# A change to a kernel

A Trainium2 kernel in Tile for eight cores. Each change is traced through the code before it is run; then its result is given, and at the end why.

## The inputs

From the reference program:

~~~python
kernel_name = 'mk_sandwich_d1_jaxref_r8_0d89ff'
~~~

The reference program's inputs, by name, type and shape, before any split over the cores:

~~~text
L0_attn_x: bfloat16 [16, 256, 128]
L0_attn_w_qkv: bfloat16 [128, 384]
L0_attn_w_out: bfloat16 [128, 128]
L0_attn_b_out: bfloat16 [128]
L0_ffn_ln1_w: bfloat16 [2, 128]
L0_ffn_ln1_b: bfloat16 [2, 128]
L0_ffn_ln2_w: bfloat16 [2, 128]
L0_ffn_ln2_b: bfloat16 [2, 128]
L0_ffn_wq: bfloat16 [2, 128, 128]
L0_ffn_wk: bfloat16 [2, 128, 128]
L0_ffn_wv: bfloat16 [2, 128, 128]
L0_ffn_wo: bfloat16 [2, 128, 128]
L0_ffn_bq: bfloat16 [2, 128]
L0_ffn_bk: bfloat16 [2, 128]
L0_ffn_bv: bfloat16 [2, 128]
L0_ffn_bo: bfloat16 [2, 128]
L0_ffn_gate_w: bfloat16 [2, 128, 8]
L0_ffn_gate_b: bfloat16 [2, 8]
L0_ffn_e_w1: bfloat16 [2, 8, 128, 512]
L0_ffn_e_b1: bfloat16 [2, 8, 512]
L0_ffn_e_w2: bfloat16 [2, 8, 512, 128]
L0_ffn_e_b2: bfloat16 [2, 8, 128]
~~~

## The kernel

This version passes the check below. Parts that the changes do not touch are left out, as marked.

~~~python
import concourse.bass as bass
from concourse import mybir
ACT = mybir.ActivationFunctionType
ALU = mybir.AluOpType
AX = mybir.AxisListType
F32 = mybir.dt.float32
BF = mybir.dt.bfloat16
U32 = mybir.dt.uint32
ENG = mybir.EngineType
T = 256
D = 128
NE = 8
SCALE = 8.0 ** -0.5
SHIFT = 56.0
NEG = -1e30
R_LO = 1e-36
R_HI = 1e33
BIG = 1e15
EPS = 1e-5
EPS2 = EPS * EPS / (1.0 + EPS)
EARLY = ((0, 48.0), (4, 32.0), (16, 16.0), (32, 0.0))
RUN = {0: 128, 1: 224, 2: 288}
NCOL = {"A": 320, "T": 320, "X": 512}
LAT = {"PE": 0.2, "V": 0.14, "A": 0.2, "P": 0.08, "Q": 0.0}
TABLE = 1.28
HANDICAP = {
    "chosen": 0.21,
    "gelu": 2.2,
    "late": 0.5,
    "send": 0.43,
    ("acc", 0): 0.14,
    ("acc", 1): 0.09,
    ("exp_stream", 0, 0): 0.29,
    ("exp_stream", 0, 1): 0.49,
    ("exp_stream", 0, 2): 1.19,
    ("exp_stream", 1, 0): 0.4,
    ("exp_stream", 1, 1): 0.32,
    ("exp_stream", 1, 2): 0.04,
    ("gate", 0, 0): 0.05,
    ("gate", 1, 0): 0.06,
    ("gate", 1, 1): 0.14,
    ("layer", 0, 0, 0): 0.13,
    ("layer", 0, 0, 1): 0.19,
    ("layer", 1, 0, 0): 0.05,
    ("layer", 1, 0, 1): 0.08,
    ("layer", 1, 1, 0): 0.06,
    ("score_stream", 0, 1): 0.23,
    ("score_stream", 1, 1): 0.08,
    ("score_stream", 1, 2): 0.11,
    ("seq", 0, 1): 0.25,
    ("seq", 1, 0): 0.09,
    ("seq", 1, 1): 0.18,
    ("value_stream", 1, 1): 0.05,
    ("value_stream", 1, 2): 0.19,
}
class Event:
    def __init__(self, time=None):
        self.time = time
class Slots:
    def __init__(self, n):
        self.freed = [0.0] * n
    @property
    def time(self):
        return self.freed[0] if self.freed else None
    def take(self):
        self.freed.pop(0)
    def free(self, t):
        self.freed.append(t)
        self.freed.sort()
class Order:
    def __init__(self):
        self.streams = []
        self.busy = {}
        self.table = "exp"
        self.warm = None
    def add(self, stream, key, t=0.0):
        self.streams.append([HANDICAP.get(key, 0.0), t, stream, next(stream)])
    def run(self):
        while self.streams:
            best = None
            for s in self.streams:
# ... lines 82 to 84 left out
                if None in times:
                    continue
                start = self.busy.get(eng, 0.0)
                if table and table != self.table:
                    start += TABLE
                start = max([start, s[1] if at is None else at] + times)
                if best is None or start + s[0] < best[0]:
                    best = start + s[0], start, s, eng, table
# ... lines 93 to 95 left out
            if eng == "PE" and self.warm:
                for _ in range(int((start - self.busy.get("PE", 0.9) - 0.1) / 0.107)):
                    self.warm()
            self.table = table or self.table
            self.busy[eng] = start + dur
            s[1] = start + dur + LAT[eng]
            try:
                s[3] = s[2].send(s[1])
            except StopIteration:
                self.streams.remove(s)
def input_shard_spec():
    cores = ("core_a", "core_b", "hbm")
    return {
        "L0_attn_x": (cores, None, None),
        "L0_ffn_e_w1": (None, cores, None, None),
        "L0_ffn_e_b1": (None, cores, None),
    }
def kernel(tc, ins, outs):
# ... lines 114 to 116 left out
    with tc.sbuf_pool(name="const", bufs=1) as cp, \
# ... lines 118 to 122 left out
        ident = cp.tile([128, 128], BF, name="ident")
# ... lines 124 to 126 left out
        def load(name, shape, src, dt=BF):
            t = cp.tile(shape, dt, name=name)
            nc.sync.dma_start(out=t[:], in_=src)
            return t
# ... lines 131 to 134 left out
        rows2 = cp.tile([4, D], BF, name="rows2")
# ... lines 136 to 139 left out
        rows1 = cp.tile([6, D], BF, name="rows1")
        for i, n in enumerate(("ln1_w", "ln1_b", "bv")):
            nc.sync.dma_start(out=rows1[2 * i:2 * i + 2, :], in_=g(n)[:, :])
        wl = cp.tile([128, 2, 4, D], BF, name="wl")
# ... lines 144 to 146 left out
        brow = cp.tile([128, 5, D], BF, name="brow")
        nc.vector.memset(brow[:], 0.0)
        nc.sync.dma_start(out=brow[0:1, 0, :], in_=ins["L0_attn_b_out"][:].unsqueeze(0))
        bqrow = load("bqrow", [1, 2, D], g("bq")[:, :].unsqueeze(0))
        borow = load("borow", [1, 2, D], g("bo")[:, :].unsqueeze(0))
# ... lines 152 to 155 left out
        for l in range(2):
            w2.append(cp.tile([128, NE, 4, D], BF, name=f"w2_{l}"))
            for e0 in range(0, NE, 2):
                nc.sync.dma_start(out=w2[l][:, e0:e0 + 2], in_=g("e_w2")[l, e0:e0 + 2].rearrange("e (p c) d -> p e c d", c=4))
        S_ = slice
        flat = lambda t: t.rearrange("p a b -> p (a b)")
        pmt = lambda shape, dt, name: psM.tile(shape, dt, name=name, tag="m")
        kept = {}
        def keep(name, shape, dt):
            if name not in kept:
                kept[name] = rp.tile(shape, dt, name=name)
            return kept[name]
        cols2 = cp.tile([128, 4], F32, name="cols2")
        cols2b = cp.tile([128, 4], BF, name="cols2b")
        cols1 = cp.tile([128, 6], F32, name="cols1")
        cols1b = cp.tile([128, 6], BF, name="cols1b")
        wf = cp.tile([128, 2, 3, D], BF, name="wf")
        bvc = cp.tile([128, 2], BF, name="bvc")
        w1f = cp.tile([128, NE, 2, 512], BF, name="w1f")
        gwf = cp.tile([128, NE], BF, name="gwf")
        gws = cp.tile([128, NE], F32, name="gws")
        mine = cp.tile([128, 2, 512], BF, name="mine")
        mhalf = cp.tile([128, 2], F32, name="mhalf")
        stats = cp.tile([128, 2, 4, 9], F32, name="stats")
        rcall = cp.tile([128, 6, 32], F32, name="rcall")
        jmask = cp.tile([128, 4, 4, 32], BF, name="jmask")
        ri = cp.tile([128, 4, 32], BF, name="ri")
        cm = cp.tile([128, 4, 32], BF, name="cm")
        cm0 = cp.tile([128, 4, 32], BF, name="cm0")
        cm1 = cp.tile([128, 2, 32], BF, name="cm1")
        e0 = cp.tile([128, 128], BF, name="e0")
        identr = cp.tile([128, 128], BF, name="identr")
        e127 = cp.tile([1, 128], BF, name="e127")
        vblk_t = [cp.tile([128, 32, 36], BF, name=f"vblk{s}") for s in range(2)]
        vblk = [t[:].rearrange("p (i g) c -> p i g c", i=8) for t in vblk_t]
        hTm = [cp.tile([128, T], BF, name=f"hTm{s}") for s in range(2)]
        hsum = [cp.tile([128, 2], F32, name=f"hsum{s}") for s in range(2)]
        econ = cp.tile([128, 2], F32, name="econ")
        oner = cp.tile([1, 128], F32, name="oner")
        ones = cp.tile([128, 128], BF, name="ones")
        flag = cp.tile([128, 16], F32, name="flag")
        flags = cp.tile([128, 8, 16], F32, name="flags")
        causal = cp.tile([128, 4, 4, 32], BF, name="causal")
        sel = cp.tile([128, 4, 32], BF, name="sel")
        iot = cp.tile([128, 2, NE], F32, name="iot")
        b2r = cp.tile([128, NE, D], BF, name="b2r")
        po_bank = psP.tile([128, 512], F32, name="po")
        def warm():
            nc.tensor.matmul(po_bank[:, 384:512], ident[:], ident[:], start=True, stop=True, skip_group_check=True)
        def network(exact):
            order = Order()
            order.warm = None if exact else warm
            m_slot, s_slot, po_slot, gt_slot = Slots(3), Slots(2), Slots(1), Slots(8)
            ev = {}
            for key in (("exps", 0), ("exps", 1), ("acc", -1)):
                ev[key] = Event(0.0)
            if exact:
                for key in ("wf", "brow", "gwf", "gws", "w1f"):
                    ev[key,] = Event(0.0)
            def event(*key):
                return ev.setdefault(key, Event())
            def moments(src, kind, s, h, mv):
                st = stats[:, kind, 2 * s + h, :]
                yield "V", 0.2, None, ()
                nc.vector.bn_stats(st[:, 0:6], src)
                t = yield "V", 0.08, None, ()
                nc.vector.bn_aggr(mv[:], st)
                return t
            def rsqrt(out, var):
                nc.gpsimd.tensor_tensor(out, var, mhalf[:, 0:1], op=ALU.pow)
            def normalize(src, tag, s, h, kind=0, dt=BF):
                mv = wp.tile([128, 2], F32, name="mv", tag="mv" + tag)
                rs = wp.tile([128, 1], F32, name="rs", tag="rs" + tag)
                cen = wp.tile([128, D], dt, name="cen", tag="cen" + tag)
                t0 = yield from moments(src, kind, s, h, mv)
                t = yield "P", 0.51, None, ()
                rsqrt(rs[:], mv[:, 1:2])
                yield "V", 0.18, t0, ()
                nc.vector.tensor_scalar(cen[:], src, mv[:, 0:1], None, op0=ALU.subtract)
                return cen, rs, mv, t
            def scaled(cen, rs, tag, at, mul=None):
                xh = wp.tile([128, D], BF, name="nrm", tag="nrm" + tag)
                yield "V", 0.17, at, ()
                if mul is None:
                    nc.vector.tensor_scalar(xh[:], cen[:], rs[:], None, op0=ALU.mult)
                else:
                    nc.vector.tensor_scalar(xh[:], cen[:], rs[:], mul, op0=ALU.mult, op1=ALU.mult)
                return xh
            def transposed(xh, tag, out=None, accum=None, finite=False):
                yield "PE", 0.22, None, (m_slot,)
                m_slot.take()
                p = pmt([128, 128], BF, "pT")
                nc.tensor.transpose(p[:], xh, ident[:])
                h = wp.tile([128, 128], BF, name="hT", tag="hT" + tag)[:] if out is None else out
                m_slot.free((yield "V", 0.14, None, ()))
                if finite:
                    nc.vector.tensor_scalar(h, p[:], BIG, -BIG, op0=ALU.min, op1=ALU.max)
                elif accum is None:
                    nc.vector.tensor_copy(h, p[0:h.shape[0], :])
                else:
                    nc.vector.tensor_scalar(h, p[0:h.shape[0], :], 1.0, None, op0=ALU.mult, op1=ALU.add, accum_out=accum)
                return h
            qk = {}
            RS = [S_(32 * q, 32 * q + 32) for q in range(4)]
            def keys_queries(s, h, a, hT, wq, wk, wv, bq, evs):
                tg = f"{s}{h}"
                yield "PE", 0.33 if bq is None else 0.43, None, (m_slot,) + evs
                m_slot.take()
                pqk = pmt([128, 2, 128], F32, "pqk")
# ... lines 265 to 268 left out
                qkT = wp.tile([128, 2, 128], BF, name="qkT", tag="qkT" + tg)
                kb = wp.tile([128, 4, 4, 32], BF, name="kb", tag="kb" + tg)
# ... lines 271 to 281 left out
                m_slot.take()
                pv = pmt([128, 4, 32], F32, "pv")
                wvj = wv.rearrange("d (g j f) -> d j g f", j=4, f=8)
                for i in range(4):
                    for j in range(4):
                        nc.tensor.matmul(pv[32 * j:32 * j + 32, i, :], hT[:, 32 * i:32 * i + 32], wvj[:, j],
                                         start=True, stop=True, skip_group_check=True)
                vc = wp.tile([128, 4, 4, 8], BF, name="vc", tag="vc" + tg)
                m_slot.free((yield "V", 0.2, None, ()))
                nc.vector.tensor_copy(vc[:].rearrange("p i g f -> p (i g f)"), flat(pv[:]))
                t = yield "P", 0.92, None, ((event("pv", s, 1, a - 1),) if a else ())
                for j in range(4):
                    r = S_(32 * j, 32 * j + 32)
                    nc.gpsimd.tensor_copy(vblk[s][r, 4 * h:4 * h + 4, :, 8 * j:8 * j + 8], vc[r])
                event("v", s, h, a).time = t
            mT = {}
            def row_max(s, h, a):
                mx = wp.tile([128, 2, 16], F32, name="rmx", tag="rmx")
                for hk in range(h + 1):
                    for q in range(4):
                        yield "PE", 1.0, None, (m_slot,) + (() if hk == h else (event("kq", s, 0, a),))
                        m_slot.take()
                        ps = pmt([128, 512], F32, "psm")
# ... lines 305 to 314 left out
                mb = wp.tile([128, 2, 4, 32], BF, name="rmb", tag="rmb")
# ... lines 316 to 324 left out
                mT[s, h] = wp.tile([128, 2, 128], BF, name="rmT", tag=f"rmT{s}{h}")
                m_slot.free((yield "V", 0.3, None, ()))
                nc.vector.tensor_copy(mT[s, h][:], p[:])
            def less_max(d, q, s, h, c0):
                for k in range(2 if exact else 0):
                    nc.tensor.matmul(d, flat(sel[RS[q]]), mT[s, h][RS[q], k, c0:128], start=False, stop=k == 1,
                                     skip_group_check=True)
            tiles, pes = {}, {}
            UNITS = [("A", 0), ("A", 1), ("T", 0), ("X", 0), ("T", 1), ("X", 1)]
            def score_stream(s, a):
                for kind, p in UNITS:
# ... lines 336 to 339 left out
                    ps = psA.tile([128, 2, 512], F32, name="ps", tag="S")
                    both = [(ps[:, z, :], 2 * p + z) for z in range(2)]
                    last = not exact
                    if kind == "X":
                        for i in range(4):
                            for d, q in both:
                                d = d[:, 128 * i:128 * i + 128]
                                nc.tensor.matmul(d, flat(kb[RS[q], i]), qT[RS[q], :], start=True, stop=last, skip_group_check=True)
                                less_max(d, q, s, 1, 0)
                    else:
                        for d, q in both:
                            nc.tensor.matmul(d[:, 0:128], flat(ri[RS[q]]), flat((cm if hq else cm0)[RS[q]]), start=True, stop=False,
                                             skip_group_check=True)
                        for i in range(4):
# ... lines 354 to 366 left out
            def exp_stream(s, a):
                for kind, p in UNITS:
                    n = NCOL[kind]
                    t = yield "A:exp", 0.06 + 2 * n * 0.833e-3, None, (event("s", s, kind, p, a), event("exps", a))
                    pe = wp.tile([128, 2, n], BF, name="pe" + kind, tag="pe" + kind, bufs=4)
                    nc.scalar.activation(pe[:], tiles[s, kind, p][:, :, 0:n], ACT.Exp, bias=0.0 if exact else -SHIFT, scale=SCALE)
                    pes[s, kind, p] = pe
                    s_slot.free(t)
                    event("e", s, kind, p, a).time = t
            pos = {}
            def value_stream(s, a):
                for h in range(2):
                    for p in range(2):
# ... lines 380 to 389 left out
                        for z in range(2):
                            q = 2 * p + z
                            for i in range(4 * h + 4):
                                for c in range(4):
# ... lines 394 to 396 left out
                                    if k < 0:
                                        m = pes[s, "X", p][:, z, 128 * i + 32 * c:][:, 0:32]
                                    else:
                                        c0 = 32 * k if k == c else RUN[k] + 32 * (c - k - 1)
                                        m = pes[s, "A" if h == 0 else "T", p][:, z, c0:c0 + 32]
                                    nc.tensor.matmul(po[32 * c:32 * c + 32, h, q, :], m, vblk[s][:, i, q, :],
                                                     start=(i == 0), stop=(k == c), skip_group_check=True)
                    event("pv", s, h, a).time = t
            def project(s, h, a, wo, brow_ap, evs):
                yield "V", 0.17, None, (event("pv", s, h, a),)
                po = pos[s][:, h]
                rc = rcall[:, 2 * a + s, 16 * h:16 * h + 16].rearrange("p (g j) -> p g j", j=4)
                nc.vector.reciprocal(rc, po[:, :, 32:36])
                o = wp.tile([128, 4, 4, 8], BF, name="o", tag=f"o{s}{h}")
# ... lines 411 to 422 left out
                return pj
            def columns(rows, n, f, bf, at):
                yield "PE", 0.15, None, (m_slot, Event(at))
                m_slot.take()
                pt = pmt([128, n], BF, "pt")
                nc.tensor.transpose(pt[:], rows[:], ident[0:n, 0:n])
                t = yield "V", 0.16, None, ()
                nc.vector.tensor_copy(f[:], pt[:])
                nc.vector.tensor_copy(bf[:], pt[:])
                m_slot.free(t)
            def prepare():
                yield from columns(rows1, 6, cols1, cols1b, 6.4)
                for l in range(2):
                    yield "V", 0.24, None, (Event(8.0),)
                    nc.vector.tensor_scalar(wf[:, l].rearrange("p a d -> p (a d)"), wl[:, l, 0:3, :].rearrange("p a d -> p (a d)"),
                                            cols1[:, l:l + 1], None, op0=ALU.mult)
                yield "PE", 0.4, None, (m_slot,)
                m_slot.take()
                pb = pmt([128, 2], F32, "pb")
                for l in range(2):
                    nc.tensor.matmul(pb[:, l:l + 1], wl[:, l, 2, :], cols1b[:, 2 + l:3 + l], start=True, stop=True)
                t = yield "V", 0.08, None, ()
                nc.vector.tensor_tensor(bvc[:], pb[:], cols1[:, 4:6], op=ALU.add)
                m_slot.free(t)
                event("wf").time = t
                yield "PE", 0.6, None, (m_slot,)
                m_slot.take()
                pb = pmt([1, 4, D], F32, "pb")
                for l in range(2):
                    nc.tensor.matmul(pb[:, l, :], bvc[:, l:l + 1], wl[:, l, 3, :], start=True, stop=True)
                    nc.tensor.matmul(pb[:, 2 + l, :], cols1b[:, 2 + l:3 + l], wl[:, l, 0, :], start=True, stop=True)
                t = yield "V", 0.7, None, ()
                nc.vector.tensor_tensor(brow[0:1, 1:3], pb[:, 0:2, :], borow[:], op=ALU.add)
                nc.vector.tensor_tensor(brow[0:1, 3:5], pb[:, 2:4, :], bqrow[:], op=ALU.add)
                m_slot.free(t)
                event("brow").time = t
            def experts():
                yield from columns(rows2, 4, cols2, cols2b, 4.0)
                m = []
                for l in range(2):
                    m.append(cp.tile([128, 128], BF, name=f"mfold{l}"))
                    yield "V", 0.24, None, (event("identr"),)
                    nc.vector.tensor_scalar(m[l][:], identr[:], cols2[:, l:l + 1], None, op0=ALU.mult)
                    nc.vector.tensor_copy(m[l][:, 127:128], cols2b[:, 2 + l:3 + l])
                for l in range(2):
                    yield "PE", 0.53, None, (m_slot, Event(5.0))
                    m_slot.take()
                    pw = pmt([128, 512], F32, "pw")
                    nc.tensor.matmul(pw[:], e127[:], b1own[:, l, :], start=True, stop=False)
                    yield "PE", 0.53, order.busy["PE"], ()
                    nc.tensor.matmul(pw[:], m[l][:], w1own[:, l, :], start=False, stop=True)
                    t = yield "A", 0.48, None, ()
                    nc.scalar.copy(mine[:, l, :], pw[:])
                    m_slot.free(t)
                yield "P", 2.3, None, ()
                with tc.collective(replica_groups=[list(range(8))], shared_outs=[w1f[:]], sems=1) as cc:
                    (recv,) = cc.sems
                    cc.remote_dma_broadcast_einops(w1f[:].rearrange("p e l f -> p e (l f)"), mine[:].rearrange("p l f -> p (l f)"),
                                                   remote_sem=recv, repeat="R p f -> S p R f")
                    cc.wait_inc(recv, 16, acquire=[w1f[:]])
                event("w1f").time = order.busy["P"]
                yield "PE", 0.2, None, (m_slot, Event(10.0))
                m_slot.take()
                pg = pmt([128, NE], F32, "pgw")
                nc.tensor.matmul(pg[:], m[0][:], gw[:, 0, :], start=True, stop=False)
                nc.tensor.matmul(pg[:], e127[:], gbrow[:, 0, :], start=False, stop=True)
                t = yield "V", 0.1, None, ()
                nc.vector.tensor_copy(gwf[:], pg[:])
                m_slot.free(t)
                event("gwf").time = t
                yield "PE", 0.2, None, (m_slot,)
                m_slot.take()
                pg = pmt([128, NE], F32, "pgs")
                nc.tensor.matmul(pg[:], m[1][:], gw[:, 1, :], start=True, stop=False)
                nc.tensor.matmul(pg[:], e127[:], gbrow[:, 1, :], start=False, stop=True)
                t = yield "V", 0.1, None, ()
                nc.vector.tensor_scalar(gws[:], pg[:], 1.0 / T, None, op0=ALU.mult)
                m_slot.free(t)
                event("gws").time = t
            def top2(wa, wb, va, vb_, p, n, meanwhile=None):
                d = wp.tile([p, n], F32, name="d", tag=f"d{p}")
                yield "V", 0.08, None, ()
                nc.vector.tensor_tensor(d[:], vb_, va, op=ALU.subtract)
                ex = wp.tile([p, n], F32, name="ex", tag=f"ex{p}")
                t = yield "P", 0.35 + 0.16 * n, None, ()
                if meanwhile:
                    order.add(meanwhile, "chosen", t - 0.6)
                nc.gpsimd.tensor_tensor(ex[:], econ[0:p, 0:n], d[:], op=ALU.pow)
                dn = wp.tile([p, n], F32, name="dn", tag=f"dn{p}")
                yield "V", 0.07, None, ()
                nc.vector.tensor_scalar(dn[:], ex[:], 1.0, None, op0=ALU.add)
                yield "V", 0.08, None, ()
                nc.vector.reciprocal(wa, dn[:])
                yield "V", 0.07, None, ()
                nc.vector.tensor_tensor(wb, ex[:], wa, op=ALU.mult)
            def token_gate(s):
                hT = hTm[s]
                yield "PE", 0.2, None, (m_slot, event("hm", s, 0, 0), event("hm", s, 1, 0), event("gwf"))
                m_slot.take()
                pg = pmt([128, 2, NE], F32, "pg")
                for b in range(2):
                    nc.tensor.matmul(pg[:, b, :], hT[:, 128 * b:128 * b + 128], gwf[:], start=True, stop=True)
                lg = wp.tile([128, 2, NE], F32, name="lg", tag="lg")
                m_slot.free((yield "V", 0.1, None, ()))
                nc.vector.tensor_copy(lg[:], pg[:])
                mx = wp.tile([128, 2, 8], F32, name="mx", tag="mx")
                ix = wp.tile([128, 2, 8], U32, name="ix", tag="ix")
                yield "V", 0.16, None, ()
                for b in range(2):
                    nc.vector.max(mx[:, b, :], lg[:, b, :])
                ww = wp.tile([128, 2, 2], F32, name="ww", tag="ww")
                xf = wp.tile([128, 2, 2], F32, name="xf", tag="xf")
                eq = [wp.tile([128, 2, NE], F32, name="eq", tag=f"eq{k}") for k in range(2)]
                def chosen():
                    yield "V", 0.16, None, ()
                    for b in range(2):
                        nc.vector.max_index(ix[:, b, :], mx[:, b, :], lg[:, b, :])
                    yield "V", 0.08, None, ()
                    nc.vector.tensor_copy(xf[:], ix[:, :, 0:2])
                    t = yield "V", 0.18, None, ()
                    for k in range(2):
                        nc.vector.tensor_tensor(eq[k][:], iot[:], xf[:, :, k:k + 1].broadcast_to([128, 2, NE]), op=ALU.is_equal)
                    event("eq", s).time = t
                yield from top2(ww[:, :, 0], ww[:, :, 1], mx[:, :, 0], mx[:, :, 1], 128, 2, chosen())
                cw = wp.tile([128, 2, NE], F32, name="cw", tag=f"cw{s}")
                yield "V", 0.18, None, (event("eq", s),)
                for k in range(2):
                    nc.vector.tensor_tensor(eq[k][:], eq[k][:], ww[:, :, k:k + 1].broadcast_to([128, 2, NE]), op=ALU.mult)
                t = yield "V", 0.1, None, ()
                nc.vector.tensor_tensor(cw[:], eq[0][:], eq[1][:], op=ALU.add)
                yield "V", 0.08, None, ()
                cwb = wp.tile([128, 2, NE], BF, name="cwb", tag="cwb")
                nc.vector.tensor_copy(cwb[:], cw[:])
                res["cw", s] = cw
                event("cw", s).time = t
                yield "PE", 0.3, None, (m_slot,)
                m_slot.take()
                pt = pmt([NE, 2, 128], BF, "pcw")
                for b in range(2):
                    nc.tensor.transpose(pt[:, b, :], cwb[:, b, :], ident[:])
                cwT = wp.tile([NE, 2, 128], BF, name="cwT", tag="cwT")
                m_slot.free((yield "V", 0.2, None, ()))
                nc.vector.tensor_copy(cwT[:], pt[:])
                yield "PE", 0.3, None, (m_slot,)
                m_slot.take()
                pb = pmt([128, 2, D], F32, "pb2")
                for b in range(2):
                    nc.tensor.matmul(pb[:, b, :], cwT[:, b, :], b2e[:], start=True, stop=True)
                t = yield "V", 0.4, None, (event("u", s, 0, 0), event("u", s, 1, 0))
                ub = wp.tile([128, 2, D], F32, name="ub", tag=f"ub{s}")
                for b in range(2):
                    nc.vector.tensor_tensor(ub[:, b, :], pb[:, b, :], res["u", s, b], op=ALU.add)
                    res["u", s, b] = ub[:, b, :]
                m_slot.free(t)
                event("ub", s).time = t
            gts = {}
            def up_stream(jobs):
                for n, (s, w1e, evs) in enumerate(jobs):
                    gt_ev = event("gt", n)
                    dur = 0.13 if n > 2 else 0.215
                    t = yield "PE", dur, None, evs + [s_slot, gt_slot]
                    s_slot.take()
                    gt_slot.take()
                    pu = psA.tile([128, 4, T], F32, name="pu", tag="S")
                    gt = wp.tile([128, 4, T], BF, name="gt", tag="gt", bufs=8)
                    w = w1e()
                    for c in range(4):
                        if c:
                            t = yield "PE", dur, order.busy["PE"], ()
                        nc.tensor.matmul(pu[:, c, :], w(c), hTm[s][:], start=True, stop=True)
                    order.add(gelu(gt, pu, gt_ev, n == 2 * NE - 1), "gelu", t)
                    gts[n] = gt
            def gelu(gt, pu, gt_ev, last):
                t = yield "A:gelu", 0.91, None, ()
                nc.scalar.activation(gt[:], pu[:], ACT.Gelu)
                s_slot.free(t)
                gt_ev.time = t
                if last:
                    event("exps", 2).time = t
            def down_stream(jobs):
                for n, (s, w2e, weights, evs, done) in enumerate(jobs):
                    dur = 0.27 if n > 2 else 0.45
                    yield "PE", dur, None, [event("gt", n), m_slot]
                    m_slot.take()
# ... lines 607 to 610 left out
                    for b in range(2):
                        if b:
                            t = yield "PE", dur, order.busy["PE"], ()
                        for c in range(4):
                            nc.tensor.matmul(py[:, b, 0:D], gt[:, c, 128 * b:128 * b + 128], w(c), start=(c == 0),
                                             stop=(c == 3))
                    gt_slot.free(t - LAT["PE"])
                    order.add(accumulate(s, py, weights, evs + [event("acc", n - 1)], done, event("acc", n)),
                              ("acc", s), t)
            def accumulate(s, py, weights, evs, done, acc_ev):
                for b in range(2):
                    t = yield "V", 0.27, None, evs if b == 0 else ()
                    if b == 0:
                        acc = wp.tile([128, 2, D], F32, name="acc", tag=f"acc{s}")
                    nc.vector.scalar_tensor_tensor(acc[:, b, :], py[:, b, 0:D], weights(b), res["u", s, b],
                                                   op0=ALU.mult, op1=ALU.add)
                    res["u", s, b] = acc[:, b, :]
                    if done:
                        event("u", s, b, done).time = t
                m_slot.free(t)
                acc_ev.time = t - LAT["V"]
            def token_jobs(s):
                ups, downs = [], []
                for e in range(NE):
                    ups.append((s, lambda e=e: (lambda c: w1f[:, e, 0, c::4]), [event("hm", s, 0, 0), event("hm", s, 1, 0), event("w1f")]))
                    downs.append((s, lambda e=e: (lambda c: w2[0][:, e, c, :]), lambda b, e=e: res["cw", s][:, b, e:e + 1],
                                  [event("cw", s)] + ([event("ub", s)] if e == NE - 1 else []), 1 if e == NE - 1 else 0))
                return ups, downs
            def seq_gate(s):
                yield "PE", 0.25, None, (m_slot, event("hm", s, 0, 1), event("hm", s, 1, 1), event("gws"))
                m_slot.take()
                pl = pmt([1, NE], F32, "pl")
                for h in range(2):
                    nc.tensor.matmul(pl[:], hsum[s][:, h:h + 1], gws[:], start=(h == 0), stop=(h == 1))
                mx = wp.tile([1, 8], F32, name="smx", tag="smx")
                ix = wp.tile([1, 8], U32, name="six", tag=f"six{s}")
                yield "V", 0.08, None, ()
                nc.vector.max(mx[:], pl[:])
                t = yield "V", 0.08, None, ()
                nc.vector.max_index(ix[:], mx[:], pl[:])
                m_slot.free(t)
                res["ix", s] = ix
                event("ix", s).time = t
                pk = wp.tile([1, 2], F32, name="pk", tag="pk")
                yield from top2(pk[:, 0:1], pk[:, 1:2], mx[:, 0:1], mx[:, 1:2], 1, 1)
                yield "PE", 0.15, None, (m_slot,)
                m_slot.take()
                pp = pmt([128, 2], F32, "pp")
                nc.tensor.matmul(pp[:], oner[:], pk[:], start=True, stop=True)
                pks = wp.tile([128, 2], F32, name="pks", tag=f"pks{s}")
                t = yield "V", 0.08, None, ()
                m_slot.free(t)
                nc.vector.tensor_copy(pks[:], pp[:])
                res["pks", s] = pks
                event("pks", s).time = t
            def seq_moe(s, h):
                if h == 0:
                    t = yield "PE", 0.9, None, (event("ix", s), event("e", 1, "X", 1, 2))
                    _, res["e", s] = nc.values_load_multi_w_load_instructions(res["ix", s][0:1, 0:2], engines=[ENG.PE],
                                                                              min_val=0, max_val=NE - 1)
                    event("e", s).time = t - LAT["PE"]
                w1c = w1f[:].rearrange("d e l (p c) -> d l c e p", c=4)
                for k in range(2):
                    for c in range(4):
                        if k == c == 0:
                            yield "PE", 0.137, None, (s_slot, gt_slot, event("e", s))
                            s_slot.take()
                            gt_slot.take()
                            pu = psA.tile([128, 8, 128], F32, name="pu", tag="S")
                            gt = wp.tile([128, 8, 128], BF, name="gt", tag="gt", bufs=8)
                        elif c % 2 == 0:
                            t = yield "PE", 0.137, order.busy["PE"], ()
                        e = res["e", s][k]
                        nc.tensor.matmul(pu[:, 4 * k + c, :], w1c[:, 1, c, bass.ds(e, 1), :].rearrange("d a p -> d (a p)"),
                                         hTm[s][:, 128 * h:128 * h + 128], start=True, stop=True)
                t = yield "A:gelu", 0.91, None, ()
                nc.scalar.activation(gt[:], pu[:], ACT.Gelu)
                s_slot.free(t)
                for k, e in enumerate(res["e", s]):
                    for c in range(4):
                        if k == c == 0:
                            yield "PE", 0.137, t, (m_slot,)
                            m_slot.take()
                            py = pmt([128, 2, D], F32, "py")
                        elif c % 2 == 0:
                            t = yield "PE", 0.137 if c == 0 else 0.21, order.busy["PE"], ()
                        nc.tensor.matmul(py[:, k, :], gt[:, 4 * k + c, :],
                                         w2[1][:, bass.ds(e, 1), c, :].rearrange("p a d -> p (a d)"), start=(c == 0), stop=False)
                    nc.tensor.matmul(py[:, k, :], e0[:], b2r[:, bass.ds(e, 1), :].rearrange("p a d -> p (a d)"), start=False, stop=True)
                gt_slot.free(t)
                for k in range(2):
                    t = yield "V", 0.27, None, (event("pks", s), event("u", s, h, 2))
                    acc = wp.tile([128, D], F32, name="acc", tag=f"sacc{s}{h}")
                    nc.vector.scalar_tensor_tensor(acc[:], py[:, k, :], res["pks", s][:, k:k + 1], res["u", s, h],
                                                   op0=ALU.mult, op1=ALU.add)
                    res["u", s, h] = acc[:]
                m_slot.free(t)
                event("u", s, h, 3).time = t
            res = {}
            def half(s, h):
                tg = f"{s}{h}"
                yield "V", 0.0, None, (Event((2.3, 3.1)[s]),)
                cen, rs, mv, t = yield from normalize(xb[s][:, h, :], tg, s, h)
                xh = yield from scaled(cen, rs, tg, t)
                hT = yield from transposed(xh[:], tg)
                yield from keys_queries(s, h, 0, hT, wqkv[:, 0:128], wqkv[:, 128:256], wqkv[:, 256:384], None, ())
                pj = yield from project(s, h, 0, w_out[:], brow[:, 0, :], (Event(9.0),))
                pjs = wp.tile([128, D], F32, name="pjs", tag="pjs" + tg)
                m_slot.free((yield "V", 0.2, None, ()))
                nc.vector.tensor_copy(pjs[:], pj[:])
                mv = wp.tile([128, 2], F32, name="mva", tag="mva" + tg)
                rs = wp.tile([128, 1], F32, name="rsa", tag="rsa" + tg)
# ... lines 723 to 729 left out
                xh = yield from scaled(cen, rc, tg, t, (1.0 + EPS) ** -0.5)
                order.add(late(s, h, xs, cen, mv, rs, mu), "late", t)
                hT = yield from transposed(xh[:], tg)
                order.add(layer(s, h, 0, hT), ("layer", s, h, 0), order.busy["V"] + LAT["V"])
            def layer(s, h, l, hT):
                tg = f"{s}{h}"
                if l:
                    order.warm = warm
                yield from keys_queries(s, h, 1 + l, hT, wf[:, l, 0, :], wf[:, l, 1, :], wf[:, l, 2, :], brow[:, 3 + l, :],
                                        (event("wf"), event("brow")))
                pj = yield from project(s, h, 1 + l, wl[:, l, 3, :], brow[:, 1 + l, :], (event("brow"),))
                u2 = keep(f"u{l}_{tg}", [128, D], F32)
                t = yield "V", 0.21, None, (event("x1", s, h),)
                nc.vector.tensor_tensor(u2[:], pj[:], res["u", s, h], op=ALU.add)
                m_slot.free(t)
                res["u", s, h] = u2[:]
                event("u", s, h, 2 * l).time = t
                cen, rs, mv, t = yield from normalize(u2[:], tg, s, h)
                xh = yield from scaled(cen, rs, tg, t)
                yield from transposed(xh[:], tg, hTm[s][0:127, 128 * h:128 * h + 128], hsum[s][0:127, h:h + 1] if l else None)
                event("hm", s, h, l).time = order.busy["V"] + LAT["V"]
                if l == 0:
                    yield "V", 0.0, None, (event("u", s, h, 1),)
                    cen, rs, mv, t = yield from normalize(res["u", s, h], tg, s, h)
                    xh = yield from scaled(cen, rs, tg, t)
                    hT = yield from transposed(xh[:], tg)
                    order.add(layer(s, h, 1, hT), ("layer", s, h, 1), order.busy["V"] + LAT["V"])
                    return
                yield "V", 0.0, None, (event("u", s, h, 3),)
# ... lines 759 to 763 left out
            def late(s, h, xs, xc, mv, rs, mu):
                tg = f"{s}{h}"
                ve = wp.tile([128, 1], F32, name="vel", tag="vel" + tg)
                ru = wp.tile([128, 1], F32, name="ru", tag="ru" + tg)
                off = wp.tile([128, 1], F32, name="off", tag="off" + tg)
# ... lines 769 to 778 left out
                res["u", s, h], res["x1", s, h] = u[:], x1[:]
                event("x1", s, h).time = t
            def send(s):
                need = [event("y", s, 0), event("y", s, 1)]
                if not exact:
                    need.append(event("bad"))
                yield "P", 0.6, None, need
                every = [keep(f"every{s}{h}", [128, 8, D], BF) for h in range(2)]
                pieces = [(every[h], kept[f"y{s}{h}"]) for h in range(2)]
                if not exact and "flags" not in res:
                    res["flags"] = True
                    pieces.append((flags, flag))
                with tc.collective(replica_groups=[list(range(8))], shared_outs=[t[:] for t, _ in pieces], sems=len(pieces)) as cc:
                    for sem, (t, mine) in zip(cc.sems, pieces):
                        cc.remote_dma_broadcast_einops(t[:], mine[:], remote_sem=sem, repeat="R p f -> S p R f")
                    for sem, (t, mine) in zip(cc.sems, pieces):
                        cc.wait_inc(sem, 16, acquire=[t[:]])
                for h in range(2):
                    nc.sync.dma_start(out=out[:, :, :].rearrange("(r s) (b p) d -> s b p r d", s=2, b=2)[s, h], in_=every[h][:])
            def check():
                ok = wp.tile([128, 192], F32, name="rok", tag="rok")
                r = rcall[:].rearrange("p a b -> p (a b)")
                yield "V", 0.25, None, [event("o", s, 1, 2) for s in range(2)]
                nc.vector.tensor_scalar(ok[:], r, R_LO, R_HI, op0=ALU.max, op1=ALU.min)
                bad = wp.tile([128, 1], F32, name="rbad", tag="rbad")
                yield "V", 0.35, None, ()
                nc.vector.scalar_tensor_tensor(ok[:], ok[:], 1.0, r, op0=ALU.mult, op1=ALU.not_equal, accum_out=bad[:])
                badb = wp.tile([128, 16], BF, name="rbadb", tag="rbadb")
                yield "V", 0.1, None, ()
                nc.vector.tensor_copy(badb[:], bad[:].broadcast_to([128, 16]))
                yield "PE", 0.2, None, (m_slot,)
                m_slot.take()
                p = pmt([128, 16], F32, "pbad")
                nc.tensor.matmul(p[:], ones[:], badb[:], start=True, stop=True)
                t = yield "V", 0.1, None, ()
                nc.vector.tensor_copy(flag[:], p[:])
                m_slot.free(t)
                event("bad").time = t
            def fold(name, n, view, axis):
                t = cp.tile([128, n], F32, name=name)
                nc.vector.tensor_reduce(t[:], view, axis=axis, op=ALU.add)
                return t
            def constants():
                yield "V", 0.5, None, ()
                nc.vector.memset(stats[:], 0.0)
                for kind, eps in enumerate((EPS, EPS2)):
                    nc.vector.memset(stats[:, kind, :, 8:9], D * eps)
                nc.vector.memset(cm1[:, 0], 0.0)
                for (q0, less), (q1, _) in zip(EARLY, EARLY[1:]):
                    nc.vector.memset(cm1[:, 1, q0:q1], less / SCALE)
                nc.vector.memset(mhalf[:], -0.5)
                nc.vector.memset(e0[:], 0.0)
                nc.vector.memset(e0[0:1, :], 1.0)
                yield "P", 0.7, 0.9, ()
                for q in range(4):
                    nc.gpsimd.affine_select(out=cm1[32 * q:32 * q + 32], in_=cm1[32 * q:32 * q + 32], pattern=[[0, 2], [1, 32]], base=0,
                                            channel_multiplier=-1, compare_op=ALU.is_ge, fill=NEG)
                yield "V", 0.2, 0.9, ()
                jm = fold("jm", 4, ident[:].rearrange("p (g j f) -> p j g f", g=4, j=4), AX.XY)
                yield "A", 0.6, 1.7, ()
                nc.scalar.copy(jmask[:], jm[:].unsqueeze(1).unsqueeze(3).broadcast_to([128, 4, 4, 32]))
                yield "V", 0.4, 1.1, ()
                rr = fold("rr", 32, ident[:].rearrange("p (q r) -> p r q", q=4), AX.X)
                jr = fold("jr", 4, ident[:].rearrange("p (q r) -> p q r", q=4), AX.X)
                yield "P", 0.3, 1.6, ()
                nc.gpsimd.affine_select(out=identr[:], in_=ident[:], pattern=[[0, 128]], base=-127,
                                        channel_multiplier=1, compare_op=ALU.not_equal, fill=-1.0)
                nc.gpsimd.memset(identr[:, 127:128], 0.0)
                event("identr").time = 2.2
                yield "A", 0.7, 2.0, ()
                nc.scalar.copy(ri[:], rr[:].unsqueeze(1).broadcast_to([128, 4, 32]))
                nc.scalar.copy(cm[:], cm1[:, 0].unsqueeze(1).broadcast_to([128, 4, 32]))
                nc.scalar.copy(cm0[:, 1:4], cm1[:, 0].unsqueeze(1).broadcast_to([128, 3, 32]))
                nc.scalar.copy(cm0[:, 0], cm1[:, 1])
                yield "V", 0.2, 1.6, ()
                nc.vector.memset(e127[:], 0.0)
                nc.vector.memset(e127[:, 127:128], 1.0)
                yield "P", 1.0, 1.9, ()
                nc.gpsimd.memset(vblk_t[0][:], 0.0)
                yield "A", 0.2, 3.0, ()
                nc.scalar.copy(vblk_t[0][:, :, 32:36], jr[:].unsqueeze(1).broadcast_to([128, 32, 4]))
                yield "P", 1.0, 4.8, ()
                nc.gpsimd.memset(vblk_t[1][:], 0.0)
                yield "A", 0.2, 6.0, ()
                nc.scalar.copy(vblk_t[1][:, :, 32:36], jr[:].unsqueeze(1).broadcast_to([128, 32, 4]))
                yield "P", 0.6, 11.0, ()
                for t, n in zip(hTm, hsum):
                    nc.gpsimd.memset(t[96:128, :], 1.0)
                    nc.gpsimd.memset(n[96:128, :], 128.0)
                yield "P", 0.1, 12.0, ()
                nc.gpsimd.iota(iot[:], pattern=[[0, 2], [1, NE]], base=0, channel_multiplier=0,
                               allow_small_or_imprecise_dtypes=True)
                yield "V", 0.2, 12.0, ()
                nc.vector.memset(econ[:], 2.718281828459045)
                nc.vector.memset(oner[:], 1.0)
                nc.vector.memset(ones[:], 1.0)
                yield "P", 0.9, 18.0, ()
                nc.gpsimd.memset(b2r[:], 0.0)
                nc.sync.dma_start(out=b2r[0:1], in_=g("e_b2")[1:2, :, :])
            with tc.manual_schedule(engines={ENG.PE, ENG.Activation, ENG.DVE, ENG.Pool}):
                if not exact:
                    order.add(constants(), "const", 0.3)
                    order.add(prepare(), "prepare")
                    order.add(experts(), "experts")
                    order.add(check(), "check")
                for s in range(2):
                    for h in range(2):
                        order.add(half(s, h), ("half", s, h))
                def attend(stream, s, a):
                    yield from stream(s, a)
                    if a < 2:
                        add_attention(stream, s, a + 1)
                def add_attention(stream, s, a):
                    order.add(attend(stream, s, a), (stream.__name__, s, a))
                for s in range(2):
                    for stream in (score_stream, exp_stream, value_stream):
                        add_attention(stream, s, 0)
                    order.add(token_gate(s), ("gate", s, 0))
                    order.add(seq_gate(s), ("gate", s, 1))
                    order.add(send(s), "send")
                    for h in range(2):
                        order.add(seq_moe(s, h), ("seq", s, h))
                ups, downs = (sum(x, []) for x in zip(token_jobs(0), token_jobs(1)))
                order.add(up_stream(ups), "up")
                order.add(down_stream(downs), "down")
                order.run()
        network(False)
        worst = cp.tile([1, 1], F32, name="worst")
        worsti = cp.tile([1, 1], mybir.dt.int32, name="worsti")
# ... lines 908 to 920 left out
~~~

## The check

Each version is built for the chip and then run in the instruction-level simulator with its race detector on. The run must end, and the outputs must be finite and agree with the reference within bounds. A version can fail by a data race, a semaphore race, a deadlock, NaN or inf, wrong values, a read of memory that it has not written, or a refusal by the build. The simulator fills memory that was never written with NaN and refuses most reads of bytes that still belong to an earlier tile. Tile gives a tile its slot at its first write; tiles of one tag take their slots in the order in which the code first writes them, while other ready work may be reordered; a deadlock over slots is found when the kernel is built.

## Change 1, to the kernel above

~~~diff
--- before.py
+++ after.py
@@ -24,34 +24,38 @@
 LAT = {"PE": 0.2, "V": 0.14, "A": 0.2, "P": 0.08, "Q": 0.0}
 TABLE = 1.28
 HANDICAP = {
-    "chosen": 0.21,
-    "gelu": 2.2,
-    "late": 0.5,
-    "send": 0.43,
-    ("acc", 0): 0.14,
-    ("acc", 1): 0.09,
-    ("exp_stream", 0, 0): 0.29,
-    ("exp_stream", 0, 1): 0.49,
-    ("exp_stream", 0, 2): 1.19,
-    ("exp_stream", 1, 0): 0.4,
-    ("exp_stream", 1, 1): 0.32,
-    ("exp_stream", 1, 2): 0.04,
-    ("gate", 0, 0): 0.05,
-    ("gate", 1, 0): 0.06,
-    ("gate", 1, 1): 0.14,
-    ("layer", 0, 0, 0): 0.13,
-    ("layer", 0, 0, 1): 0.19,
-    ("layer", 1, 0, 0): 0.05,
-    ("layer", 1, 0, 1): 0.08,
-    ("layer", 1, 1, 0): 0.06,
-    ("score_stream", 0, 1): 0.23,
-    ("score_stream", 1, 1): 0.08,
-    ("score_stream", 1, 2): 0.11,
-    ("seq", 0, 1): 0.25,
-    ("seq", 1, 0): 0.09,
-    ("seq", 1, 1): 0.18,
-    ("value_stream", 1, 1): 0.05,
-    ("value_stream", 1, 2): 0.19,
+    "check": 0.3,
+    "chosen": 0.1,
+    "const": 0.33,
+    "experts": 0.14,
+    "gelu": 2.04,
+    "late": 0.48,
+    "send": 1.36,
+    ("acc", 0): 0.08,
+    ("acc", 1): 0.02,
+    ("exp_stream", 0, 0): 0.16,
+    ("exp_stream", 0, 1): 0.24,
+    ("exp_stream", 0, 2): 0.63,
+    ("exp_stream", 1, 0): 0.22,
+    ("exp_stream", 1, 1): 0.35,
+    ("exp_stream", 1, 2): 1.64,
+    ("gate", 0, 0): 0.16,
+    ("gate", 0, 1): 0.08,
+    ("half", 0, 1): 0.03,
+    ("half", 1, 1): 0.07,
+    ("layer", 0, 0, 0): 0.11,
+    ("layer", 0, 0, 1): 0.08,
+    ("layer", 0, 1, 0): 0.12,
+    ("layer", 1, 1, 0): 0.07,
+    ("layer", 1, 1, 1): 0.06,
+    ("score_stream", 0, 2): 0.01,
+    ("score_stream", 1, 1): 0.06,
+    ("seq", 0, 0): 0.26,
+    ("seq", 0, 1): 0.19,
+    ("seq", 1, 0): 0.12,
+    ("value_stream", 0, 2): 0.02,
+    ("value_stream", 1, 0): 0.09,
+    ("value_stream", 1, 1): 0.24,
 }
 class Event:
     def __init__(self, time=None):
~~~

### Trace

1. The diff has one hunk, all in `HANDICAP`.
 - Keys added: `"const": 0.33`, `"check": 0.3`, `"experts": 0.14`, a `gate` key, some `half`, `layer`, `seq` and stream keys.
 - Values altered: `chosen`, `gelu`, `late`, `send`, `acc`, `exp_stream`, `gate`, and some `layer`, `seq`, `score_stream` and `value_stream` keys.
 - Keys dropped, hence 0: for example `("gate", 1, 0)`, `("score_stream", 0, 1)`, `("seq", 1, 1)`.
 - No tile, shape, tag, bank, semaphore or index is edited. The code order in which the streams emit instructions changes, under `tc.manual_schedule` for PE, Activation, DVE and Pool.

2. How a handicap acts. `add` stores `HANDICAP.get(key, 0.0)`; `run` takes the stream with the least `start + s[0]`. The handicap applies to every step of a stream, and `start` is at least `busy[eng]`. A stream at 0.33 therefore loses an engine repeatedly while others become ready within 0.33 of its free time. Lines 82 to 84 and 93 to 95 are left out; the printed rule suffices for the estimates below.

3. Which orders are protected by events? `event("wf")`, `event("gwf")`, `event("identr")`, `event("u", ...)`, `event("hm", ...)` and `event("pv", ...)` have time None until the producer is emitted, and `if None in times: continue` holds the reader. Slots return through `m_slot.free`, `s_slot.free` and `gt_slot.free`. Changed values on `gelu`, `acc`, `exp_stream`, `seq` and `gate` cannot move a reader ahead of such a producer. This closes those keys as far as printed.

4. Is `const` protected in the same way? Only `identr` has an event. `e127`, `vblk_t`, `hTm`, `hsum`, `iot`, `econ`, `oner`, `ones` and `b2r` are written by `constants()` at a fixed `at` with no event on their readers. Their order rests on the numbers alone, and `const` goes from 0 to 0.33. This has to be followed.

5. Early trips of `const` (key is start + 0.33): V 0.3 to 0.8; P 0.9 to 1.6; V 0.9 to 1.1; A 1.7 to 2.3; V 1.1 to 1.5; P 1.6 to 1.9 (`identr`); A 2.3 to 3.0, key 2.63. Before 2.63, `half(0,0)` emits its V step at 2.3 and `bn_stats` 2.44 to 2.64. Next in `const` is `yield "V", 0.2, 1.6, ()` for `e127`: start 2.64, key 2.97.

6. V from here, with half(s,h) as hsh:
 - h01 `bn_stats` key 2.67, to 2.84. h00 aggregate to 2.92. h01 aggregate key 3.01, to 3.06. `const` is now at 3.39.
 - h00 `cen` to 3.24; h10 `bn_stats` 3.38 to 3.58; `const` at 3.91.
 - h01 `cen` key 3.61, to 3.76; h00 `scaled` to 3.93; h10 aggregate to 4.01; h11 `bn_stats` key 4.08, to 4.21; `const` at 4.54.
 - h01 `scaled` key 4.24, to 4.38; h10 `cen` to 4.56; h00 transpose copy to 4.70; h11 aggregate key 4.77, to 4.78; h10 `scaled` to 4.95; `const` at 5.28.
 - h01 transpose copy to 5.09; h11 `cen` key 5.16, to 5.27; the `columns` copy of `experts` key 5.41, to 5.43; `const` at 5.76.
 With a handicap of 0 `const` would have won V at 2.64. Now it is passed on every trip.

7. Does a gap open on V before `experts` needs `e127`? Part of `keys_queries` is left out. Counting only printed V work: h11 `scaled` at 5.51, key 5.58, to 5.68; h10 transpose copy to 5.82; first `mfold` key 5.96, to 6.06; second `mfold` available 6.20, key 6.34, against `const` at 6.06 + 0.33 = 6.39. The second fold wins narrowly and ends at 6.44. The h11 transpose copy, available about 6.38, has key 6.51 and ends at 6.58, leaving `const` at 6.91. Unseen steps that land on V would push `const` later, though they could also delay `experts`.

8. The reader. After the second fold, `experts` reaches `yield "PE", 0.53, None, (m_slot, Event(5.0))` with time 6.58, key 6.72. It emits `nc.tensor.matmul(pw[:], e127[:], b1own[:, l, :], start=True, stop=False)`. No event names `e127`. If a slot and PE are free, key 6.72 precedes 6.91, so the matmul is emitted before `nc.vector.memset(e127[:], 0.0)`. Tile takes dependencies from code order, so a read emitted first has no earlier write to wait on. The `e127` bytes are then never written at the read.

9. Could a lack of `m_slot` save it? There are three slots, held at times by `pqk`, `pT` and `pv`. Most printed releases of `m_slot` go with a V step, so a wait for a slot tends to mean V is occupied, which delays `const` too. The left-out lines leave some room for a gap of 0.33, so the finding is strong but not certain.

10. Second hazard, the same stuck step. `nc.gpsimd.memset(vblk_t[0][:], 0.0)` follows `e127` in `const`. The first `nc.gpsimd.tensor_copy(vblk[s][r, ...], vc[r])` comes 0.14 after the `pv` copy ends on V, while the stuck V step is at least 0.33 after V's busy time. If V stays packed until then, the copy is emitted first and the later memset wipes it. The Trainium skill's GPSIMD page says consecutive Pool instructions are not a barrier between cores, but here Tile orders the pair by code order; the fault would be that order itself. Those wiped values would be finite and wrong, seen only at the outputs.

11. Later constants. `hTm` at 11.0, `iot` and `econ` at 12.0 and `b2r` at 18.0 come long before `token_gate` and `seq_moe`, which follow two or three attention rounds. Even several late steps leave microseconds. The A copy at 6.0 into `vblk_t[1][:, :, 32:36]` competes with `exp_stream` at 0.16 and 0.22 and could slip, but it comes behind the earlier faults.

12. Other keys: `check` at 0.3 is covered by `event("bad")` in `send`; `late` by `event("x1", s, h)`; `chosen` by `event("eq", s)`. `send` at 1.36 delays the collective only, and its event list is intact. No closed cycle of data dependencies appears, because a reader behind an event already has its producer emitted, and a read emitted first has no earlier write to wait on.

13. Weighing: event-protected keys are harmless. The `const` handicap starves an unprotected chain of first writes, while `experts` at 0.14 advances past it. The fault met first is the matmul reading `e127` before its memset, ahead of the `vblk` overwrite. The forecast is a read of unwritten memory, with some doubt from the left-out steps of `keys_queries`.

Verdict before the run: it reads memory that it has not written, or goes out of bounds (chance of passing: 24 in 100).

### Result

The version read memory that it had not written, or went out of bounds.

~~~text
concourse.bass_interp.WorkerFailure: Worker process crashed during simulation: 1 (exit code 1), 2 (exit code 1), 3 (exit code 1), 4 (exit code 1), 5 (exit code 1), 6 (exit code 1), 7 (exit code 1), 8 (exit code 1)
Worker 1 raised RuntimeError: Attempt to read data for sbuf tensor vblk0_185 (id: 45) accessed memory that's partially uninitialized
(The other workers' errors are in this exception's `raised`, and on stderr.)
~~~

## Trying a fix

The message names `vblk0`, which is `vblk_t[0]`, read while part of it is unwritten. Step 10 followed the same late memset but expected an overwrite. The copies of `vc` in `keys_queries` fill only diagonal blocks; `value_stream` multiplies by all 36 columns of `vblk[s][:, i, q, :]`. The rest comes from `nc.gpsimd.memset(vblk_t[0][:], 0.0)` and the copy into columns 32:36, steps of `const` that no printed event ties to a reader. With `"const": 0.33`, its V step for `e127` is passed repeatedly from 2.64 on, as steps 5 to 7 recount, so both writes likely come after the first such matmul. One repair lets `const` win its engines once its times are due. Removing that entry does so for every unprotected constant, `e127` and `vblk_t[1]` included; an event on one tile would hold back only the readers that wait on it.

~~~diff
--- before.py
+++ after.py
@@ -27,5 +27,4 @@
     "check": 0.3,
     "chosen": 0.1,
-    "const": 0.33,
     "experts": 0.14,
     "gelu": 2.04,
~~~

At handicap 0, `const` takes V at 2.64 for `e127`, then P for the first `vblk_t` memset and A for its columns 32:36, all before the first `vc` copy. The later steps at 4.8, 6.0 and 11.0 also win once their engine is free. No count or space changes. The other retuned keys stay and could hide an order fault in left-out lines, but their printed readers wait on events or slots, so a pass is likely. Chance of passing: 86 in 100.

The patched version passed the check.

The run confirms that the build now emits the writes of `vblk0` in time, on no chip. It cures the order by handicap alone and gives up one retuned entry. "their printed readers wait on events or slots" is false for `econ`, which `top2` reads with neither. "for every unprotected constant" restores a priority, not a guarantee: an event before the first `vc` copies would mend that for `vblk_t`, and likewise one each for `e127`, `econ` and `b2r`. "takes V at 2.64 for `e127`" is false too: at handicap 0 the copy on A before it has key 2.3, and the `e127` step can then start as soon as V is free, before the first `bn_stats`.

## Why change 1 failed

The deciding rule is that dependencies follow emission order, and that only an event, or a reader's stream added after the write, holds a reader back until its writer is emitted. This holds between streams; within one stream the code order does it. It comes from the code and from how Tile tracks accesses. Before the change only handicap 0 and the modelled times kept the memset early. A chip would be harmed: the matmul would take in stale bytes, and the later memset would wipe copied values.

The trace in hindsight. The trace reached the outcome mainly by a different read. Step 4 decided it: constants without events, handicap from 0 to 0.33.

Step 13 is false: "The fault met first is the matmul reading `e127` before its memset"; the message names `vblk0`. Step 8's emission before `e127` is not confirmed, and step 7 rested on left-out `keys_queries` lines. Step 6 also misorders two pairs. By the printed rule h10 `cen`, ready at 4.15, has key 4.21 and goes ahead of h01 `scaled` at key 4.24. Likewise h10 `scaled` can start at 4.74 with key 4.74, ahead of the h11 aggregate at key 4.77, so its later times shift; `const`, at 5.03 there, is passed either way. Its "With a handicap of 0 `const` would have won V at 2.64" is false as well: with that handicap the `e127` step would have been emitted before the `bn_stats` that ends at 2.64.

Step 10 found the right pair of writes but missed their reader, and its "finite and wrong, seen only at the outputs" does not hold for this run: the simulator refused the matmul's read of bytes the late memset had not reached.

The result settles the doubt on `vblk_t[0]`. The patched version passes with handicap 0 for `constants()` and no new event, so whether `e127` or `vblk_t[1]` was also read too early in the failing version stays open.

To carry over. When a change alters a priority in a greedy emission order, list every buffer whose first write is ordered with its readers only by modelled times, and ask whether a reader, or a partial write that must follow it, can be emitted before that first write.
